# A change to a kernel

A Trainium2 kernel in raw Bass. Each change is traced through the code before it is run; then its result is given, and at the end why.

## The inputs

The reference program's inputs, by name, type and shape:

~~~text
x: float32 [64, 64, 128]
ctx_1024: float32 [64, 64, 128]
g_xattn: float32 [2]
g_ffn: float32 [2]
L0_xattn_Wq: float32 [128, 128]
L0_xattn_Wk: float32 [128, 128]
L0_xattn_Wv: float32 [128, 128]
L0_xattn_Wo: float32 [128, 128]
L0_ffn_ln1_w: float32 [2, 128]
L0_ffn_ln1_b: float32 [2, 128]
L0_ffn_ln2_w: float32 [2, 128]
L0_ffn_ln2_b: float32 [2, 128]
L0_ffn_wq: float32 [2, 128, 128]
L0_ffn_wk: float32 [2, 128, 128]
L0_ffn_wv: float32 [2, 128, 128]
L0_ffn_wo: float32 [2, 128, 128]
L0_ffn_bq: float32 [2, 128]
L0_ffn_bk: float32 [2, 128]
L0_ffn_bv: float32 [2, 128]
L0_ffn_bo: float32 [2, 128]
L0_ffn_gate_w: float32 [2, 128, 8]
L0_ffn_gate_b: float32 [2, 8]
L0_ffn_e_w1: float32 [2, 8, 128, 512]
L0_ffn_e_b1: float32 [2, 8, 512]
L0_ffn_e_w2: float32 [2, 8, 512, 128]
L0_ffn_e_b2: float32 [2, 8, 128]
L1_xattn_Wi_w: float32 [8, 384]
L1_xattn_Wi_b: float32 [8]
L1_xattn_Wf_w: float32 [8, 384]
L1_xattn_Wf_b: float32 [8]
L1_xattn_gn_w: float32 [128]
L1_xattn_gn_b: float32 [128]
L1_ffn_weight_int8: int8 [128, 128]
L1_ffn_weight_scale: float32 [128, 1]
L1_ffn_bias: float32 [128]
~~~

## The kernel

This version passes the check below. Parts that the changes do not touch are left out, as marked.

~~~python
from contextlib import ExitStack
import concourse.bass as bass
from concourse import mybir
P = 128
NSEQ, SEQ, D = 64, 64, 128
TOK = NSEQ * SEQ
NT = TOK // P
SPT = P // SEQ
HEADS, HD = 16, 8
MH, MHD = 8, 16
NE, DFF = 8, 512
CH = DFF // P
BLK = 512
NB = TOK // BLK
# ... lines 15 to 20 left out
NCH = 4
# ... lines 22 to 140 left out
def build(nc, A, out):
    with ExitStack() as ctx:
# ... lines 143 to 197 left out
        before = sb("before", [NSEQ, NSEQ])
# ... lines 199 to 234 left out
        xw8 = work[:, :].rearrange("p (b n) -> p b n", b=NB)
# ... lines 236 to 319 left out
        ps_s = psum("ps_s", 1024)
# ... lines 321 to 336 left out
        rows_ps rows_added
        xg_tr cg_tr xg_sb cg_sb gates_ps gates_sb gate_link gexp_ready gln_ready
        csum_ps gi_ready lsig_ready gate_step at_ps mt_ps nm_ready a_ready d_ready ctil_ready qcopy_ready col_ready sum_ready cent_ready sqsum_ready gained emd_ready
        vb16_ready gn_link square_ready gve_ready gstd_ready nbias_ready late_loaded x0_loaded x1_loaded x2_loaded x3_loaded inner_ready row_done stats_done first_done second_done biased fin_link qb_ready amax_ready amrow_ps
        scale_ps scale_ready q8_ready q8t_ps q8t_ready acc8_ready o1_ready o3_ready xb_ready xd_ready
        ctx0_loaded ctx1_loaded out_stored """
        S = {n: sem(n) for n in names.split()}
# ... lines 344 to 376 left out
        FIN = NCH
        XD = (NB - ACT_GROUPS) * SUB
# ... lines 379 to 423 left out
        def _(sp):
# ... lines 425 to 491 left out
            sp.wait_ge(S["rows_ps"], NB)
# ... lines 493 to 508 left out
        def _(pool):
# ... lines 510 to 653 left out
            pool.wait_ge(S["pre_sb"], 2 * NB)
# ... lines 655 to 670 left out
            pool.wait_ge(S["cg_sb"], NB)
            pool.wait_ge(S["xg_sb"], NB)
# ... lines 673 to 689 left out
        def _(act):
# ... lines 691 to 770 left out
            def seq_affine(g):
                act.wait_ge(S["pre_tr"], NB + g + 1)
# ... lines 773 to 796 left out
            for g in range(NB):
# ... lines 798 to 837 left out
            for g in range(NB):
                seq_affine(g)
                if g + 2 < NB:
# ... lines 841 to 879 left out
            for g in range(1, NB - 2):
                x_copy(g)
            softplus(0)
            x_copy(NB - 2)
            x_copy(NB - 1)
# ... lines 885 to 928 left out
        def _(pe):
# ... lines 930 to 938 left out
            def keep_streaming(n):
                for _ in range(n):
                    mm(ps_s[:, 0:512], identb[:, :], causal[:, :, :].rearrange("p a b -> p (a b)"))
# ... lines 942 to 1040 left out
            def seq_transpose(g):
                pe.wait_ge(S["xn_ready"], PRE1 + (g + 1) * SUB)
                seen(pe, S["pre_sb"], NB + g - 1)
# ... lines 1044 to 1088 left out
            for g in range(NB + 1):
                if g < NB:
# ... lines 1091 to 1094 left out
            for k in range(PIECES):
                invert(k)
                if k >= PIECES // 4:
                    keep_streaming(3 if k < PIECES - 1 else 14)
            pipeline(pe, [(1, turn_transpose, XBUFS), (3, turn_second, XBUFS), (1, turn_hidden)], NTURN)
            pipeline(pe, [step for step in attention(1, 1, SELF1) if step])
            def context_group(g):
                pe.wait_ge(ctx_loaded[g // (NB // 2)], 8 * NT + 16)
                seen(pe, S["cg_sb"], g - 1)
                for q in range(SUB):
                    i = nc.tensor.transpose((ps_o, ps_v)[g % 2][:, q * P:(q + 1) * P], tile(ctx_rows, g * SUB + q), ident[:, :])
                i.then_inc(S["cg_tr"], 1)
            def gate_product(t, src, part):
                a = 512 * (t // HALF) + 16 * (t % HALF)
                return mm(ps_t[:, a:a + 16 + PAD], src, wg_wide[:, part, :], False, True)
            def context_gates(g):
                pe.wait_ge(S["cg_sb"], g + 1)
                for t in range(g * SUB, (g + 1) * SUB):
                    gate_product(t, tile(ctx_t, t), 1)
            pe.wait_ge(S["y_ready"], ATT[1] + NT)
            context_group(0)
            pe.wait_ge(S["x_updated"], UPD[1] + NT)
            context_group(1)
            context_group(2)
            for g in range(NB):
                seq_transpose(g)
                if g + 3 < NB:
                    context_group(g + 3)
            pe.wait_ge(S["hmean_ready"], NB)
            mm(ps_a[0:NSEQ, 0:NE], hmean[:, :], gatew[:, 1, :]).then_inc(S["seqlog_ready"], 1)
            pe.wait_ge(S["route_link"], ROUTE_AT(1, ROUTE_COUNTS))
            mm(ps_a[0:NSEQ, 0:NE], before[:, :], counts[:, :])
            mm(ps_a[:, NE:2 * NE], ones_seq[:, :], counts[:, :]).then_inc(S["place_ps"], 1)
            pe.wait_ge(S["route_link"], ROUTE_AT(1, ROUTE_LINKS[1]))
            nc.tensor.transpose(ps_o[0:NE, 0:NSEQ], cw[0:NSEQ, 0, :], ident[0:NSEQ, 0:NSEQ]
                                ).then_inc(S["place_ps"], 1)
            pe.wait_ge(S["place_link"], 1)
            mm(ps_x[:, 2 * PLACES:2 * PLACES + NSEQ], b2w[:, :], cw_t[:, :]).then_inc(S["place_ps"], 1)
            pe.wait_ge(S["place_link"], PLACE_TABLES)
            for v in range(2):
                for k in range(2):
                    i = mm(ps_x[:, v * PLACES:(v + 1) * PLACES], ones_seq[:, :], at_place[:, v, k, :],
                           k == 0, k == 1)
            i.then_inc(S["place_ps"], 1)
            def quad_hidden(t, par):
                pe.wait_ge(S["hs_ready"], t + 1)
                pe.wait_ge(S["w1s_ready"], t + 1)
                for c in range(CH):
                    i = mm((ps_s, ps_t)[par][:, c * QN:(c + 1) * QN], w1s[:, par, c * P:(c + 1) * P], hs[:, par, :])
                i.then_inc(S["quad_hid"], 1)
            def quad_second(t, par):
                pe.wait_ge(S["quad_gelu"], t + 1)
                pe.wait_ge(S["w2s_ready"], t + 1)
                seen(pe, S["quad_added"], t - 1)
                for c in range(CH):
                    i = mm((ps_o, ps_v)[par][:, 0:QN], w2s[:, par, c * D:(c + 1) * D], gels[:, par, c * QN:(c + 1) * QN],
                           c == 0, c == CH - 1)
                i.then_inc(S["quad_out"], 1)
            keep_streaming(14)
            pe.wait_ge(S["tables_ready"], 1)
            pipeline(pe, [(3, quad_second), (1, quad_hidden)], NQUAD, 2)
            wide = HALF + PAD // 16
            for g in range(2):
                mm(ps_t[:, 512 * g:512 * g + wide * 16].rearrange("p (t n) -> p t n", n=16), ones_row[:, :],
                   rows[:, R_GI:R_GI + 16].unsqueeze(1).to_broadcast([1, wide, 16]), True, False)
            pe.wait_ge(S["quad_added"], NQUAD)
            for b in range(NB):
                seen(pe, S["rows_added"], b - 1)
                for k in range(SUB):
                    c = (b * SUB + k) * P
                    i = nc.tensor.transpose(ps_s3[:, b % 2, k * P:(k + 1) * P], inner[:, c:c + P], ident[:, :])
                i.then_inc(S["rows_ps"], 1)
                context_gates(b)
            def x_group(g):
                if g < ACT_GROUPS:
                    pe.wait_ge(S["xn_ready"], MLSTM + (g + 1) * SUB)
                else:
                    pe.wait_ge(S["xd_ready"], (g + 1 - ACT_GROUPS) * SUB)
                seen(pe, S["xg_sb"], g - 1)
                for q in range(SUB):
                    i = nc.tensor.transpose((ps_x, ps_a)[g % 2][:, q * P:(q + 1) * P], xw8[:, g, q * P:(q + 1) * P],
                                            ident[:, :])
                i.then_inc(S["xg_tr"], 1)
            def x_gates(g):
                pe.wait_ge(S["xg_sb"], g + 1)
# ... lines 1180 to 1185 stand in the diff
                return a[:, g * HALF:(g + 1) * HALF, :].rearrange("p t h -> p (t h)")
            def turn_inputs(g):
                pe.wait_ge(S["gi_ready"], g + 1)
                nc.tensor.transpose(ps_o[:, g * P:(g + 1) * P], flat(gates_i, g), ident[:, :]).then_inc(S["at_ps"], 1)
            def turn_forgets(g):
                pe.wait_ge(S["lsig_ready"], g + 1)
                nc.tensor.transpose(ps_v[:, g * P:(g + 1) * P], flat(lsig, g), ident[:, :]).then_inc(S["csum_ps"], 1)
            def turn_maxes(g):
                pe.wait_ge(S["nm_ready"], g + 1)
                nc.tensor.transpose(ps_v[:, (2 + g) * P:(3 + g) * P], nm_t[:, g, :], ident[:, :]).then_inc(S["mt_ps"], 1)
            for g in range(NB):
                if g == NB - 3:
                    turn_inputs(0)
                if g == NB - 2:
                    turn_forgets(0)
                i = x_gates(g)
                if g == NB // 2 - 1:
                    i.then_inc(S["gates_ps"], 1)
                if g + 2 < NB:
                    x_group(g + 2)
            i.then_inc(S["gates_ps"], 1)
            turn_inputs(1)
# ... lines 1208 to 1213 stand in the diff
                seen(pe, S["d_ready"], t - 1)
                mm(ps_t[:, par * 512:(par + 1) * 512], lhs_all[0:ROWS_IN, bass.ds(t * P, P)],
                   rhs_all[0:ROWS_IN, bass.ds(t, 1), :].rearrange("p a n -> p (a n)")).then_inc(S["a_ready"], 1)
            def scores16(t, par):
                pe.wait_ge(S["qcopy_ready"], t + 1)
                pe.wait_ge(S["kbd_ready"], ATT["m"] + t + 1)
                seen(pe, S["ctil_ready"], t - 1)
                pe.sem_inc(S["scores_begun"], 1)
                for s in range(SPT):
                    for r in range(2):
                        h_ = slice(64 * r, 64 * r + 64)
                        i = mm((ps_s3, ps_xa3)[par][64 * s:64 * s + 64, r, 0:4 * SEQ], qts[h_, par, s * SEQ:(s + 1) * SEQ],
                               km16[h_, par, s, :, :].rearrange("p h k -> p (h k)"))
                i.then_inc(S["scores_ready"], 1)
                if isinstance(t, int) and t == 0:
                    turn_maxes(1)
            def weigh16(t, par, slot):
                if isinstance(t, int) and t == 1:
                    pe.wait_ge(S["emd_ready"], 1)
                pe.wait_ge(S["ctil_ready"], t + 1)
                pe.wait_ge(S["vb16_ready"], t + 1)
                seen(pe, S["cent_ready"], t - 1)
                pe.sem_inc(S["scores_begun"], 1)
                for h in range(MH):
                    for s in range(SPT):
                        r = slice(64 * s, 64 * s + 64)
                        a = h * (MHD + 1)
# ... lines 1241 to 1250 stand in the diff
                for v in range(QT):
                    i = nc.tensor.transpose(q8ps[par][:, v * P:(v + 1) * P], q8[:, par, v * P:(v + 1) * P], identb[:, :])
                i.then_inc(S["q8t_ps"], 1)
            def q8_product(t, par):
                pe.wait_ge(S["q8t_ready"], t + 1)
                seen(pe, S["o1_ready"], t - 1)
                for v in range(QT):
                    i = mm((ps_o, ps_v)[par][:, v * D:(v + 1) * D], q8t[:, par, v * P:(v + 1) * P], w8t[:, :])
                i.then_inc(S["acc8_ready"], 1)
            pe.wait_ge(S["fin_link"], FIN + 3)
            pipeline(pe, [(4, q8_product), (2, q8_transpose)], NT // QT)
        @block.vector
        def _(dve):
            V = nc.vector
            def sums_step(src, need=None, base=0, done="bn_done"):
                def sums(t, par):
                    if need:
                        dve.wait_ge(S[need], base + t + 1)
                    V.bn_stats(stats[:, bass.ds(t, 1), :].rearrange("p a s -> p (a s)"), tile(src, t)
                               ).then_inc(S[done], 1)
                return sums
            def row_means(k, need, a=0, b=NT, twice=False, done="bn_done"):
                k -= NGROUP if k >= CH_PRE1 else 0
                n = [STAT_LINKS * k]
                def link(i):
                    n[0] += 1
                    i.then_inc(S["stat_link"], 1)
                    dve.wait_ge(S["stat_link"], n[0])
                c = slice(a, b)
                dve.wait_ge(S[done], need)
                even, odd = stats[:, c, 1], stats[:, c, 4]
                link(V.tensor_tensor(half_gap[:, c], even, odd, ALU.subtract))
                link(V.tensor_tensor(mean[:, c], even, odd, ALU.add))
                link(V.tensor_scalar(mean[:, c], mean[:, c], 0.5, None, ALU.mult))
                link(V.scalar_tensor_tensor(half_gap[:, c], half_gap[:, c], 0.25, half_gap[:, c], ALU.mult, ALU.mult))
                link(V.tensor_tensor(var[:, c], stats[:, c, 2], stats[:, c, 5], ALU.add))
                link(V.scalar_tensor_tensor(var[:, c], var[:, c], 1.0 / D, half_gap[:, c], ALU.mult, ALU.add))
                if twice:
                    V.tensor_scalar(vares[:, 1, c], var[:, c], 1.0 + EPS, EPS * EPS, ALU.mult, ALU.add)
                V.tensor_scalar(vares[:, 0, c], var[:, c], EPS, None, ALU.add).then_inc(S["vare_ready"], 1)
                assert n[0] == STAT_LINKS * (k + 1)
            def row_rstd(k, a=0, b=NT, twice=False, bias=False):
                n_, c = (2 if twice else 1), slice(a, b)
                dve.wait_ge(S["std_ready"], k + 1)
                V.reciprocal(rstds[:, 0:n_, c], stds[:, 0:n_, c]).then_inc(S["rstd_ready"], 1)
                dve.wait_ge(S["rstd_ready"], k + 1)
                if twice or bias:
                    V.scalar_tensor_tensor(nbias[:, c], mean[:, c], -1.0, rstd[:, c], ALU.mult, ALU.mult
                                           ).then_inc(S["nbias_ready"], 1)
            def row_stats(k, need):
                row_means(k, need)
                row_rstd(k)
            def norm_step(src, base, tb, scale):
                def fn(t, par):
                    if isinstance(t, int):
                        seen(dve, S["xt_ready"], TB[tb] + t - 1)
                    V.tensor_scalar(xn[:, par, :], tile(src, t), mean[:, bass.ds(t, 1)], scale[:, bass.ds(t, 1)],
                                    ALU.subtract, ALU.mult).then_inc(S["xn_ready"], 1)
                return fn
            def shift_step(base):
                def fn(t, par):
                    dve.wait_ge(S["scores_ready"], ATT[base] + t + 1)
                    s3 = ps_s[:, :].rearrange("p (h k) -> p h k", k=SEQ)
                    V.tensor_reduce(rowmax[:, par, :], s3, AXX, ALU.max).then_inc(S["max_ready"], 1)
                    dve.wait_ge(S["max_ready"], ATT[base] + t + 1)
                    V.tensor_tensor(shifted[:, par, :].rearrange("p (h k) -> p h k", k=SEQ), s3,
                                    rowmax[:, par, :].unsqueeze(2).to_broadcast([P, HEADS, SEQ]), ALU.subtract
                                    ).then_inc(S["shifted_ready"], 1)
                return fn
            def y_step(base):
                def fn(t, par):
                    dve.wait_ge(S["o_ready"], ATT[base] + t + 1)
                    o3_ = ps_o[:, 0:HEADS * (HD + 1)].rearrange("p (h d) -> p h d", h=HEADS)
                    V.reciprocal(recip[:, par, :].unsqueeze(2), o3_[:, :, HD:HD + 1]).then_inc(S["recip_ready"], 1)
                    dve.wait_ge(S["recip_ready"], ATT[base] + t + 1)
                    V.tensor_tensor(y[:, par, :].rearrange("p (h d) -> p h d", h=HEADS), o3_[:, :, 0:HD],
                                    recip[:, par, :].unsqueeze(2).to_broadcast([P, HEADS, HD]), ALU.mult
                                    ).then_inc(S["y_ready"], 1)
                return fn
            def add_step(base, dst, scale):
# ... lines 1331 to 1380 left out
            def seq_norm(g):
                if g >= 2:
                    dve.wait_ge(S["pre_tr"], NB + g - 1)
# ... lines 1384 to 1387 left out
            def seq_sum(g):
                dve.wait_ge(S["pre_sb"], NB + g + 1)
# ... lines 1390 to 1392 left out
            def top_step():
                dve.wait_ge(S["logits_ps"], NB)
# ... lines 1395 to 1493 left out
            for g in range(NB):
# ... lines 1495 to 1529 left out
            for g in range(NB + 2):
                if g < NB:
# ... lines 1532 to 1596 left out
            def add_rows(b):
                dve.wait_ge(S["rows_ps"], b + 1)
                c = slice(b * BLK, (b + 1) * BLK)
                V.scalar_tensor_tensor(x_res[:, c], ps_s3[:, b % 2, :], tg[:, 2:3], x_res[:, c], ALU.mult, ALU.add
                                       ).then_inc(S["rows_added"], 1)
            def block_sums(b):
                dve.wait_ge(S["rows_added"], b + 1)
# ... lines 1604 to 1618 left out
            for b in range(1, NB // 2 + 1):
# ... lines 1620 to 1622 left out
            add_rows(NB // 2 + 1)
            block_sums(NB // 2)
            row_rstd(CH_M0, 0, NT // 2, False, True)
            for b in range(NB // 2 + 2, NB):
                add_rows(b)
                block_sums(b - 1)
            block_sums(NB - 1)
# ... lines 1630 to 1632 left out
            for g in range(ACT_GROUPS + 1, NB):
# ... lines 1634 to 1707 left out
            def head_norms():
# ... lines 1709 to 1740 left out
                dve.wait_ge(S["xb_ready"], NB)
# ... lines 1742 to 1752 left out
            def largest(q):
                dve.wait_ge(S["xn_ready"], NORM1 + min((q + 1) * CHT, NT - DVE_LAST))
                V.tensor_reduce(ends[:, q:q + 1], inner[:, q * CHT * D:(q + 1) * CHT * D], AXX, ALU.max,
                                apply_absolute_value=True).then_inc(S["fin_link"], 1)
# ... lines 1757 to 1765 left out
            dve.wait_ge(S["fin_link"], FIN)
            V.tensor_reduce(amax[:, :], ends[:, :], AXX, ALU.max).then_inc(S["amax_ready"], 1)
            dve.wait_ge(S["amrow_ps"], 1)
            V.tensor_reduce(am1[:, 1:2], ps_a[0:1, 0:P], AXX, ALU.max).then_inc(S["fin_link"], 1)
            dve.wait_ge(S["fin_link"], FIN + 1)
            V.tensor_scalar(am1[:, 0:1], am1[:, 1:2], 1.0 / 127.0, EPS, ALU.mult, ALU.max).then_inc(S["scale_ready"], 1)
            dve.wait_ge(S["scale_ps"], 1)
            V.reciprocal(xscale[:, 1:2], ps_v[:, 0:1]).then_inc(S["fin_link"], 1)
            V.tensor_copy(xscale[:, 0:1], ps_v[:, 0:1]).then_inc(S["fin_link"], 1)
            dve.wait_ge(S["fin_link"], FIN + 3)
# ... lines 1776 to 1810 left out
~~~

## The check

Each version is built for the chip and then run in the instruction-level simulator with its race detector on. The run must end, and the outputs must be finite and agree with the reference within bounds. A version can fail by a data race, a semaphore race, a deadlock, NaN or inf, wrong values, a read of memory that it has not written, or a refusal by the build. The simulator fills memory that was never written with NaN and refuses most reads of bytes that still belong to an earlier tile.

## Change 1, to the kernel above

~~~diff
--- before.py
+++ after.py
@@ -1180,6 +1180,8 @@
                 for t in range(g * SUB, (g + 1) * SUB):
                     i = gate_product(t, tile(h_t, t), 0)
                 return i
+            pe.wait_ge(S["rows_added"], NB)
+            keep_streaming(5)
             x_group(0)
             x_group(1)
             def flat(a, g):
@@ -1208,6 +1210,7 @@
             turn_maxes(0)
             keep_streaming(12)
             turn_forgets(1)
+            keep_streaming(9)
             def decay_step(t, par):
                 if isinstance(t, int) and t in (0, 7):
                     pe.wait_ge(am_spread[t // 7], STORED[2 + t // 7] + 16 * SPREADS)
@@ -1241,10 +1244,13 @@
                         i = mm((ps_o, ps_v)[par][r, a:a + VCOLS], ctil[r, par, h * SEQ:(h + 1) * SEQ], v17[r, slot, a:a + VCOLS])
                 i.then_inc(S["o_ready"], 1)
             pipeline(pe, [(3, weigh16, DUPS), (0, decay_step), (1, scores16)], unroll=8)
+            pe.wait_ge(S["fin_link"], FIN - 2)
+            keep_streaming(10)
             pe.wait_ge(S["amax_ready"], 1)
             nc.tensor.transpose(ps_a[0:1, 0:P], amax[:, :], ident[:, :]).then_inc(S["amrow_ps"], 1)
             pe.wait_ge(S["scale_ready"], 1)
             mm(ps_v[:, 0:1], ones_row[:, :], am1[:, 0:1]).then_inc(S["scale_ps"], 1)
+            keep_streaming(3)
             def q8_transpose(t, par):
                 pe.wait_ge(S["q8_ready"], t + 1)
                 seen(pe, S["q8t_ready"], t - 1)
~~~

### Trace

1. Hunks in order.
   - Hunk 1, before `x_group(0)`: PE waits `rows_added` >= NB (TOK = 4096, NB = 8), then `keep_streaming(5)` writes `ps_s[:, 0:512]` from `identb` and `causal`.
   - Hunk 2, after `turn_forgets(1)`: `keep_streaming(9)`, same bytes.
   - Hunk 3, after the mLSTM pipeline: PE waits `fin_link` >= FIN - 2 = 2, then `keep_streaming(10)`.
   - Hunk 4, after the `scale_ps` matmul: `keep_streaming(3)`.

2. Operand legality. `mm(ps_s[:, 0:512], identb[:, :], causal...)` is the body of an existing helper. 512 fp32 columns are 2048 bytes, one bank, the most one matmul may write according to the Trainium skill's page on PSUM. `ps_s` has 1024 columns, so two banks. The helper already runs with 14, before the quads, and with 12, after `turn_maxes(0)`. No new name or allocation appears.

3. Hunk 1, readers of bank 0. The transposes write `ps_s3[:, b % 2, ...]`: b = 0, 2, 4, 6 use half 0. The printed reader is `add_rows(b)`, `ps_s3[:, b % 2, :]`, with `.then_inc(S["rows_added"], 1)` on the reading instruction. Before the change, PE had only reached `seen(pe, S["rows_added"], 6)` at b = 7. Could the stream overwrite block 6 before its read? `rows_added` >= 8 needs b = 0 through 7, so block 6 (increment 7) and block 7 are both read. Quad contents of `ps_s` are older: `quad_added` >= NQUAD precedes the transposes that already overwrote this bank.

4. Hunk 1, can the wait be met? The eighth increment is `add_rows(7)`, needing `rows_ps` >= 8. PE issues that transpose at b = 7, ahead of the new wait. DVE order is `add_rows(5)`, `block_sums(4)`, `row_rstd(CH_M0, ...)`, then `add_rows(6)` and `add_rows(7)`. Does `row_rstd` need PE work now held back? It waits on `std_ready`, a root of the first half's statistics. `x_group(0)` itself needs `xn_ready`, rows normalised with those statistics, so that root must precede anything consuming `xg_tr`. The ACT lines around it and the rest of `block_sums` are left out; no printed DVE line before `add_rows(7)` waits on `xg_tr`, `gates_ps` or other later PE work. No cycle shows.

5. Hunk 1, stream operands. SP waits `rows_ps` >= 8 before some unprinted loads. Might they replace `causal`? The existing `keep_streaming(12)` reads `causal` and `identb` later than this with no wait of its own beside it; the target of the SP load is not shown.

6. Hunk 2. Just before are `keep_streaming(12)` and `turn_forgets(1)`, which writes `ps_v[:, 128:256]`. Nothing between them puts data that anyone wants into `ps_s`. The next user is `scores16(0)`, par 0, writing `ps_s3[.., r, 0:256]` on the same PE queue. The skill's tensor engine page says MATMULs start and complete in program order, so the scores land last. Its `scores_ready` increment follows those writes, hence DVE or ACT reads cannot meet the stream.

7. Accumulation bits. Do the streams break an open group in bank 0? Each stream matmul uses the helper's default flags. Its neighbours are single-shot transposes or score products, each on separate columns or quadrants without adding. `ps_o`, `ps_v`, `ps_t` are separate tensors. The two-row gate seeds in `ps_t` (`True, False`) stay open across hunk 1, but the stream's zero region is a bank of `ps_s`, so those bits survive.

8. Hunk 3, last readers of `ps_s`. Scores for even t sit in `ps_s3` and are consumed to make `ctil`. `weigh16` holds `pe.wait_ge(S["ctil_ready"], t + 1)` for every t, the last being NT - 1 = 31. PE therefore leaves the pipeline after all of the score reads that `ctil_ready` reports; the instruction that reads them is left out. `scores16` itself reuses these banks behind `seen(... "ctil_ready", t - 1)`, consistent with that meaning.

9. Hunk 3, the semaphore. `largest(q)` increments `fin_link` on DVE for q = 0 to 3; later printed increments are also DVE. A wait for 2 is met by the second in-order increment. Could it hang? `amax_ready`, which PE needed next anyway, follows DVE's wait for FIN = 4. The value 2 is passed on the way and adds no dependency. No clear appears.

10. Hunk 4. It follows the `ps_v` matmul whose increment is already attached. `q8_transpose` follows on PE; if `q8ps` includes `ps_s`, program order again places those writes afterwards, and DVE's `xscale` reads touch `ps_v`.

11. Weighing. The riskiest access is hunk 1's overwrite of bank 0 against `add_rows(6)`, closed by `pe.wait_ge(S["rows_added"], NB)`. The remaining doubt is an unseen `ps_s` reader or ACT wait. The forecast is a pass.

Verdict before the run: it passes the check (chance of passing: 88 in 100).

### Result

The version passed the check. It also gave the right result on a Trainium2 chip.

## Why change 1 passed

A near version failed with a data race:

~~~text
PsumBankConflict: PSUM bank conflict (core 0): DVE READ(ps_s) and the earlier PE WRITE(ps_s) both use PSUM bank 0, partitions 0-31, and nothing orders them: the earlier instruction is PE instruction #5117 and engine DVE is only synchronized with PE instructions through #5100.
Prior Instruction I-6966 :  PE Matmult out=[dt.float32@ps_s_set:[[1024, 128], [1, 512]]] in=[dt.bfloat16@causal_set:[[512, 128], [1, 512]], dt.bfloat16@identb_set:[[128, 128], [1, 128]]] start_tensor_calc=True stop_tensor_calc=True tile_size=(128, 128) tile_position=(0, 0) 
[cut]
~~~

From that version to this one:

~~~diff
--- before.py
+++ after.py
@@ -1181,4 +1181,5 @@
                     i = gate_product(t, tile(h_t, t), 0)
                 return i
+            pe.wait_ge(S["rows_added"], NB)
             keep_streaming(5)
             x_group(0)
~~~

The tightest place is bank 0 of `ps_s`. The row transposes use `ps_s3[:, b % 2, ...]`, so block 6 lies there, and DVE reads it in `add_rows(6)`. PE's last guard in that loop is `seen(pe, S["rows_added"], b - 1)`. At b = 7 it concerns reuse of the other half and does not cover block 6's read. `keep_streaming(5)` then writes `ps_s[:, 0:512]`, the whole of bank 0.

`pe.wait_ge(S["rows_added"], NB)` closes this. The increment is attached to the reading instruction, and the eighth follows `add_rows(6)` and `add_rows(7)`.

The near version differs only by lacking that line. Its message names a DVE READ of `ps_s` and an earlier PE Matmult with `causal_set` and `identb_set`, which is the stream's form, with DVE ordered only through PE #5100 against the write #5117. The DVE read is likely `add_rows(6)`; the printed part does not name the line. The deciding rule comes from the message and the PSUM page of the Trainium skill: two engines must not use one bank and quadrant without an order between them.

The other added streams follow PE's own work, or `ctil_ready` waits that `weigh16` makes for every tile. The `fin_link` wait for FIN - 2 = 2 asks for less than DVE reaches before `amax_ready`.

The trace in hindsight. The forecast was right. Step 3 decided it: block 6 is in bank 0, its read gives increment 7, and the wait asks for 8. Step 7 is false in "The two-row gate seeds": the printed loop issues two matmuls whose operands, `ones_row` and a `[1, wide, 16]` broadcast, have one row each. Its conclusion about the `ps_s` bank still stands.

Steps 4 and 5 left unprinted ACT and SP lines open, step 8 the instruction that reads the scores, and step 10 the contents of `q8ps`. Step 9 took q = 0 to 3 from NCH = 4, since the calls are not printed. The pass settles those doubts for the simulator. The separate chip run gave the right result.

To carry over. When filler matmuls are added after a double-buffered transpose loop, check that PE waits for the other engine's read of the last block in the filler's bank; the loop's own reuse guard stops short of it.
